# Mamba cascade with convolutional FFN, then attention and top-two expert mixture

A Trainium2 kernel in Tile, and a series of changes to it. Each change is traced through the code, then its result is given.

`layer0` takes group-norm statistics, then runs a seed Mamba over eight 512-column blocks for all four images at once, and two cascaded Mamba layers per image, followed by a merge and a convolutional feed-forward step that stores to the DRAM tile `td`. Each Mamba block is cut into four chunks of 128 columns, and in `chunk` the `front` of a lane runs two lanes ahead of its `back`. `layer1` reads `td`, computes q, k and v, runs four-head attention with a maximum-subtracted softmax, and ends with a top-two expert mixture per 512-column block. TensorE writes PSUM, VectorE and ScalarE read it, GpSimd works only on SBUF, and the DMAs are issued from the sync, scalar and gpsimd queues. The semaphores are generated from the recorded tile accesses, and a tile's slot is handed on only after all accesses to the earlier tile.

## The inputs

The reference program's inputs, by name, type and shape:

~~~text
x: float32 [4, 128, 64, 64]
L0_conv_seed_tok_w: float32 [8, 128]
L0_conv_seed_tok_b: float32 [8]
L0_conv_seed_detok_w: float32 [128, 8]
L0_conv_seed_detok_b: float32 [128]
L0_conv_sm_in_w: float32 [66, 8]
L0_conv_sm_in_b: float32 [66]
L0_conv_sm_conv_w: float32 [48, 3]
L0_conv_sm_conv_b: float32 [48]
L0_conv_sm_A_log: float32 [2]
L0_conv_sm_D: float32 [2]
L0_conv_sm_dt_bias: float32 [2]
L0_conv_sm_rms_w: float32 [16]
L0_conv_sm_out_w: float32 [8, 16]
L0_conv_cm_in_w: float32 [2, 196, 16]
L0_conv_cm_in_b: float32 [2, 196]
L0_conv_cm_conv_w: float32 [2, 160, 3]
L0_conv_cm_conv_b: float32 [2, 160]
L0_conv_cm_A_log: float32 [2, 4]
L0_conv_cm_D: float32 [2, 4]
L0_conv_cm_dt_bias: float32 [2, 4]
L0_conv_cm_rms_w: float32 [2, 32]
L0_conv_cm_out_w: float32 [2, 16, 32]
L0_conv_cross_W: float32 [8, 8]
L0_conv_norm1_w: float32 [128]
L0_conv_norm1_b: float32 [128]
L0_conv_norm2_w: float32 [128]
L0_conv_norm2_b: float32 [128]
L0_conv_fc1_w: float32 [256, 128]
L0_conv_fc1_b: float32 [256]
L0_conv_dw_w: float32 [256, 1, 3, 3]
L0_conv_dw_b: float32 [256]
L0_conv_fc2_w: float32 [128, 256]
L0_conv_fc2_b: float32 [128]
L0_conv_skip_scale: float32 [1]
L1_attn_Wq: float32 [128, 128]
L1_attn_bq: float32 [128]
L1_attn_Wk: float32 [128, 128]
L1_attn_bk: float32 [128]
L1_attn_Wv: float32 [128, 128]
L1_attn_bv: float32 [128]
L1_attn_gamma: float32 [128]
L1_attn_beta: float32 [128]
L1_attn_Wo: float32 [128, 128]
L1_attn_bo: float32 [128]
L1_ffn_router_w: float32 [128, 8]
L1_ffn_router_b: float32 [8]
L1_ffn_expert_w: float32 [8, 128, 128]
L1_ffn_expert_b: float32 [8, 128]
~~~

## The kernel

This version passes the check below.

~~~python
from contextlib import ExitStack
import numpy as np
import concourse.bass as bass
import concourse.tile as tile
from concourse import mybir
from concourse.masks import make_identity
F32 = mybir.dt.float32
BF16 = mybir.dt.bfloat16
U32 = mybir.dt.uint32
AF = mybir.ActivationFunctionType
ALU = mybir.AluOpType
AX = mybir.AxisListType
PSUM = bass.MemoryType.PSUM
NBATCH, C, IMG = 4, 128, 64
L = IMG * IMG
LB = 512
NBLK = L // LB
Q = 128
NCH = LB // Q
NHEAD, HD = 4, 32
NEXP = 8
NEG = -(2.0 ** 100)
class Spec:
    def __init__(self, nh, n, nl, row0, rows):
        self.nh, self.n, self.nl = nh, n, nl
        self.row0, self.rows = row0, rows
        self.ng = nl // 4
        self.np = nl // 2
        self.di = nh * 8
        self.iz = 0
        self.ix = self.iz + self.ng
        self.ib = self.ix + self.ng
        self.ic = self.ib + self.np
        self.io = self.ic + self.np
        self.idt = self.io + self.ng
        self.nw = self.idt + 1
SEED = Spec(nh=2, n=16, nl=4, row0=32, rows=8)
CASC = Spec(nh=4, n=64, nl=8, row0=16, rows=16)
MCOLS = ["bz", "bx", "bB", "bC", "wx0", "wx1", "wx2", "wB0", "wB1", "wB2", "wC0", "wC1",
         "wC2", "cx", "cB", "cC", "D", "rms", "bdt", "dtb", "alog"]
def pack_mamba(s, in_w, in_b, conv_w, conv_b, A_log, D, dt_bias, rms_w, out_w):
    di, n = s.di, s.n
    W = np.zeros((128, s.nw, 128), np.float32)
    cols = np.zeros((128, len(MCOLS)), np.float32)
    inT = in_w.T
    for lane in range(s.nl):
        r = slice(s.row0 * lane, s.row0 * lane + s.rows)
        g, j = lane // 4, lane % 4
        p, q = lane // 2, lane % 2
        hp = slice(32 * j, 32 * j + di)
        bc = slice(64 * q, 64 * q + n)
        W[r, s.iz + g, hp] = inT[:, :di]
        W[r, s.ix + g, hp] = inT[:, di:2 * di]
        W[r, s.ib + p, bc] = inT[:, 2 * di:2 * di + n]
        W[r, s.ic + p, bc] = inT[:, 2 * di + n:2 * di + 2 * n]
        W[hp, s.io + g, r] = out_w.T
        for dup in (0, 32):
            W[r, s.idt, dup + 4 * lane:dup + 4 * lane + s.nh] = inT[:, 2 * di + 2 * n:]
    def put(name, stride, v):
        for o in range(0, 128, stride):
            cols[o:o + len(v), MCOLS.index(name)] = v
    put("bz", 32, in_b[:di])
    for name, stride, o, w in (("x", 32, 0, di), ("B", 64, di, n), ("C", 64, di + n, n)):
        put("b" + name, stride, in_b[di + o:di + o + w])
        for k in range(3):
            put(f"w{name}{k}", stride, conv_w[o:o + w, k])
        put("c" + name, stride, conv_b[o:o + w])
    put("D", 32, np.repeat(D, 8))
    put("rms", 32, rms_w)
    put("bdt", 4, in_b[2 * di + 2 * n:])
    put("dtb", 4, dt_bias)
    put("alog", 4, A_log)
    return W.reshape(128, -1), cols
def cat(parts):
    at, where, arrays = 0, {}, []
    for name, a in parts:
        a = np.asarray(a, np.float32).reshape(a.shape[0], -1)
        if a.shape[0] < 128:
            a = np.concatenate([a, np.zeros((128 - a.shape[0], a.shape[1]), np.float32)])
        where[name] = (at, at + a.shape[1])
        arrays.append(a)
        at += a.shape[1]
    return np.ascontiguousarray(np.concatenate(arrays, 1)), where
def constants():
    part = np.arange(128)
    row = np.arange(32)
    lane, head = row // 4, row % 4
    hp_head = (part % 32) // 8
    parts = [
        ("avg", np.full((128, 128), 1.0 / 128)),
        ("grp", (part[:, None] // 4 == part[None] // 4) / 4.0),
        ("ms_seed", (part[:, None] // 32 == part[None] // 32) / 16.0),
        ("ms_casc", (part[:, None] // 32 == part[None] // 32) / 32.0),
        ("mix", (part[:, None] % 16 == np.arange(16)[None])),
        ("iota", np.tile(np.arange(NEXP), (128, NCH))),
        ("hm", head[:, None] == np.arange(4)[None]),
        ("reset", np.tile(np.arange(LB) % Q != 0, (64, 1))),
        ("nlm", np.concatenate([np.zeros((32, 8)), -1.0 * (lane[:, None] == np.arange(8)[None])])),
        ("rep0", (row[:, None] == 4 * (part // 32) + hp_head)),
        ("rep1", (row[:, None] == 4 * (4 + part // 32) + hp_head)),
    ]
    for name, s in (("seed", SEED), ("casc", CASC)):
        parts.append(("sel_" + name, lane[:, None] % 2 == part[None] // 64))
        pm = (lane[:, None, None] // 2 == np.arange(s.np)[:, None]) & (
            head[:, None, None] == np.arange(4)[None, None])
        parts.append(("pm_" + name, pm.reshape(32, -1)))
    rt = np.concatenate([np.zeros((32, 4)), head[:, None] == np.arange(4)[None]])
    lt = np.concatenate([lane[:, None] == np.arange(8)[None], np.zeros((32, 8))])
    return cat(parts), cat([("rt", np.repeat(rt, Q, 1)), ("lt", np.repeat(lt, Q, 1))])
def pack_inputs(a):
    def lk(name):
        return np.asarray(a["L0_conv_" + name])
    def at(name):
        return np.asarray(a["L1_attn_" + name])
    def fk(name):
        return np.asarray(a["L1_ffn_" + name])
    (const, wc), (init, wi) = constants()
    arrays = {"x": np.ascontiguousarray(np.asarray(a["x"]).reshape(NBATCH, C, L)),
              "const": const, "init": init}
    names = ("in_w", "in_b", "conv_w", "conv_b", "A_log", "D", "dt_bias", "rms_w", "out_w")
    arrays["w_seed"], arrays["c_seed"] = pack_mamba(SEED, *(lk("sm_" + n) for n in names))
    for i in range(2):
        arrays[f"w_casc{i}"], arrays[f"c_casc{i}"] = pack_mamba(CASC, *(lk("cm_" + n)[i] for n in names))
    tok = np.zeros((128, 32), np.float32)
    tok[:, :8] = lk("seed_tok_w").T
    tokb = np.zeros((4, 32), np.float32)
    tokb[:, :8] = lk("seed_tok_b")
    detok = np.zeros((4, 32, 128), np.float32)
    detok[:, :8] = lk("seed_detok_w").T
    arrays["pb"], wb = cat([
        ("tok", tok), ("tokb", tokb.reshape(128, 1)), ("detok", detok.reshape(128, 128)),
        ("detok_b", lk("seed_detok_b")[:, None]),
        ("cross", np.repeat(lk("cross_W"), 16, 0)),
        ("n1w", lk("norm1_w")[:, None]), ("n1b", lk("norm1_b")[:, None]),
        ("n2w", lk("norm2_w")[:, None]), ("n2b", lk("norm2_b")[:, None]),
        ("fc1", lk("fc1_w").T), ("fc1_b", lk("fc1_b").reshape(2, 128).T),
        ("dw", lk("dw_w").reshape(2, 128, 9).transpose(1, 0, 2)),
        ("dw_b", lk("dw_b").reshape(2, 128).T),
        ("fc2", lk("fc2_w").reshape(128, 2, 128).transpose(2, 1, 0)),
        ("fc2_b", lk("fc2_b")[:, None]),
        ("skip", np.repeat(lk("skip_scale")[:, None], 128, 0)),
    ])
    arrays["pc"], wcc = cat([
        ("wq", at("Wq")), ("wk", at("Wk")), ("wv", at("Wv")), ("wo", at("Wo")),
        ("bq", at("bq")[:, None]), ("bk", at("bk")[:, None]), ("bo", at("bo")[:, None]),
        ("bv", np.repeat(at("bv")[None], 128, 0)),
        ("gamma", at("gamma")[:, None]), ("beta", at("beta")[:, None]),
        ("rw", fk("router_w")), ("rb", np.repeat(fk("router_b")[None], 128, 0)),
        ("ew", fk("expert_w").transpose(1, 0, 2)),
        ("eb", fk("expert_b")),
    ])
    return arrays, {"const": wc, "init": wi, "pb": wb, "pc": wcc}
class Cols:
    def __init__(self, t, where):
        self.t, self.where = t, where
    def __call__(self, name, rows=None):
        lo, hi = self.where[name]
        return self.t[:, lo:hi] if rows is None else self.t[rows, lo:hi]
class Shared:
    def __init__(self, nc, const, ident, eps, init, fix):
        self.nc, self.const, self.ident, self.eps = nc, const, ident, eps
        self.ident16 = fix.tile([128, 128], BF16, name="ident16")
        nc.vector.tensor_copy(self.ident16, self.ident)
        self.mask = fix.tile([128, 4, Q], BF16, name="mask")
        nc.gpsimd.memset(self.mask, 0.0)
        nc.gpsimd.affine_select(out=self.mask, in_=self.mask, compare_op=ALU.is_ge, fill=NEG,
                                base=0, pattern=[[0, 4], [1, Q]], channel_multiplier=-1)
        self.RT, self.LT, self.XP = [], [], []
        for i in range(2):
            rt = fix.tile([64, 4, Q], F32, name=f"rt{i}")
            nc.gpsimd.tensor_copy(rt.rearrange("p a b -> p (a b)"), init("rt", slice(0, 64)))
            lt = fix.tile([64, 8, Q], F32, name=f"lt{i}")
            nc.gpsimd.tensor_copy(lt.rearrange("p a b -> p (a b)"), init("lt", slice(0, 64)))
            xp = fix.tile([128, 8, 160], F32, name=f"xp{i}")
            nc.gpsimd.memset(xp, 0.0)
            self.RT.append(rt)
            self.LT.append(lt)
            self.XP.append(xp)
        self.turn = 0
    def ps(self, name):
        return self.psw.tile([128, LB], F32, tag="w", name=name)
class Mamba:
    def __init__(self, sh, spec, name, w, cols, fix):
        self.sh, self.s, self.name = sh, spec, name
        nc = sh.nc
        self.kind = name[:4]
        self.W = fix.tile([128, spec.nw, 128], F32, name="W_" + name)
        nc.scalar.dma_start(out=self.W.rearrange("p a b -> p (a b)"), in_=w)
        self.cols = fix.tile([128, len(MCOLS)], F32, name="cols_" + name)
        nc.scalar.dma_start(out=self.cols, in_=cols)
        self.bdt = fix.tile([64, 1], F32, name="bdt_" + name)
        nc.vector.tensor_add(self.bdt, self.col("bdt", slice(0, 64)), self.col("dtb", slice(0, 64)))
        self.A = fix.tile([64, 1], F32, name="A_" + name)
        nc.scalar.activation(self.A, self.col("alog", slice(0, 64)), AF.Exp)
        nc.vector.tensor_scalar(self.A, self.A, -1.0, None, ALU.mult)
        ncv = spec.ng + 2 * spec.np
        self.halo = fix.tile([128, ncv, 2], F32, name="halo_" + name)
        self.state = None
    def col(self, name, rows=slice(0, 128)):
        i = MCOLS.index(name)
        return self.cols[rows, i:i + 1]
    def reset(self):
        nc, s = self.sh.nc, self.s
        nc.gpsimd.memset(self.halo, 0.0)
        self.state = self.sh.work.tile([128, s.np, 32], F32, tag="st_" + self.name, bufs=2,
                                       name="st0_" + self.name)
        nc.gpsimd.memset(self.state, 0.0)
    def block(self, xin):
        sh, s, nc = self.sh, self.s, self.sh.nc
        big, work = sh.big, sh.work
        xs = big.tile([128, 2, LB], F32, tag="xs", name="xs")
        zs = big.tile([128, 2, LB], F32, tag="zs", bufs=1, name="zs")
        Bc = big.tile([128, 4, LB], F32, tag="Bc", name="Bc")
        Cc = big.tile([128, 4, LB], F32, tag="Cc", name="Cc")
        ps = sh.ps("ps_dt")[0:64, :]
        nc.tensor.matmul(ps, lhsT=self.W[:, s.idt, 0:64], rhs=xin, start=True, stop=True)
        u = work.tile([64, LB], F32, tag="u", bufs=1, name="u")
        nc.vector.tensor_scalar(u, ps, self.bdt, 0.0, ALU.add, ALU.min)
        rl = work.tile([64, LB], F32, tag="rl", bufs=1, name="rl")
        nc.vector.tensor_scalar(rl, ps, self.bdt, 0.0, ALU.add, ALU.max)
        nc.gpsimd.tensor_sub(u, u, rl)
        nc.scalar.activation(u, u, AF.Exp)
        w1 = work.tile([64, LB], F32, tag="w1", bufs=1, name="w1")
        nc.vector.tensor_scalar(w1, u, 1.0, None, ALU.add)
        lw = work.tile([64, LB], F32, tag="lw", name="lw")
        nc.scalar.activation(lw, w1, AF.Ln)
        nc.vector.scalar_tensor_tensor(w1, w1, 1.0, u, ALU.subtract, ALU.subtract)
        nc.vector.tensor_sub(lw, lw, w1)
        nc.vector.tensor_add(lw, lw, rl)
        sd = lw
        nc.vector.tensor_scalar(rl, sd, self.A, None, ALU.mult)
        acs = work.tile([64, LB], F32, tag="acs", name="acs")
        nc.vector.tensor_tensor_scan(acs, sh.const("reset", slice(0, 64)), rl, 0.0, ALU.mult, ALU.add)
        acs3 = acs.rearrange("p (c q) -> p c q", q=Q)
        hi = slice(32, 64)
        u3 = u.rearrange("p (c q) -> p c q", q=Q)
        nc.vector.tensor_sub(u3[hi], acs3[hi, :, Q - 1:Q].to_broadcast([32, NCH, Q]), acs3[hi])
        nc.scalar.activation(u[hi], u[hi], AF.Exp)
        nc.vector.tensor_mul(sd[hi], sd[hi], u[hi])
        cde = work.tile([32, NCH], F32, tag="cde", name="cde")
        nc.scalar.activation(cde[:, :, None], acs3[0:32, :, Q - 1:Q], AF.Exp)
        npm = s.np * 4
        cdx = work.tile([32, NCH, npm], F32, tag=f"cdx{npm}", name="cdx")
        nc.gpsimd.tensor_mul(cdx, cde[:, :, None].to_broadcast([32, NCH, npm]),
                             sh.const("pm_" + self.kind, slice(0, 32))[:, None, :].to_broadcast([32, NCH, npm]))
        ps = sh.ps("ps_cd")[:, 0:NCH * npm]
        nc.tensor.matmul(ps, lhsT=sh.const("sel_" + self.kind, slice(0, 32)),
                         rhs=cdx.rearrange("p a b -> p (a b)"), start=True, stop=True)
        cd = work.tile([128, NCH, npm], F32, tag=f"cd{npm}", name="cd")
        nc.vector.tensor_copy(cd.rearrange("p a b -> p (a b)"), ps)
        pt = sh.pst.tile([128, NCH, 64], F32, tag="t", name="pt_sd")
        for c in range(NCH):
            nc.tensor.transpose(pt[:, c, :], sd[:, c * Q:(c + 1) * Q], sh.ident[0:64, 0:64])
        sdT = work.tile([128, NCH, 64], F32, tag="sdT", name="sdT")
        nc.vector.tensor_copy(sdT, pt)
        eA = big.tile([128, 2, LB], F32, tag="eA", bufs=1, name="eA")
        for g in range(s.ng):
            ps = sh.ps("ps_ea")
            nc.tensor.matmul(ps, lhsT=sh.const(f"rep{g}", slice(0, 32)), rhs=acs[0:32, :],
                             start=True, stop=True)
            nc.scalar.activation(eA[:, g, :], ps, AF.Exp)
        for g in range(s.ng):
            ps = sh.ps("ps_z")
            nc.tensor.matmul(ps, lhsT=self.W[:, s.iz + g, :], rhs=xin, start=True, stop=True)
            nc.scalar.activation(zs[:, g, :], ps, AF.Silu, bias=self.col("bz"))
        todo = [("x", s.ix + g, xs[:, g, :]) for g in range(s.ng)]
        for p in range(s.np):
            todo += [("B", s.ib + p, Bc[:, p, :]), ("C", s.ic + p, Cc[:, p, :])]
        for i, (kind, iw, out) in enumerate(todo):
            ps = sh.ps("ps_in")
            nc.tensor.matmul(ps, lhsT=self.W[:, iw, :], rhs=xin, start=True, stop=True)
            raw = work.tile([128, LB + 2], F32, tag="raw", bufs=3, name="raw")
            nc.scalar.activation(raw[:, 2:], ps, AF.Identity, bias=self.col("b" + kind))
            nc.gpsimd.tensor_copy(raw[:, 0:2], self.halo[:, i, :])
            nc.gpsimd.tensor_copy(self.halo[:, i, :], raw[:, LB:])
            nc.vector.tensor_scalar(out, raw[:, 0:LB], self.col(f"w{kind}0"), self.col("c" + kind),
                                    ALU.mult, ALU.add)
            nc.vector.scalar_tensor_tensor(out, raw[:, 1:LB + 1], self.col(f"w{kind}1"), out,
                                           ALU.mult, ALU.add)
            nc.vector.scalar_tensor_tensor(out, raw[:, 2:LB + 2], self.col(f"w{kind}2"), out,
                                           ALU.mult, ALU.add)
            nc.scalar.activation(out, out, AF.Silu)
        ysb = big.tile([128, 2, LB], F32, tag="ysb", bufs=1, name="ysb")
        for c in range(NCH):
            self.chunk(c, acs3, sdT, cd, eA, xs, Bc, Cc, ysb)
        for g in range(s.ng):
            y = ysb[:, g, :]
            nc.vector.scalar_tensor_tensor(y, xs[:, g, :], self.col("D"), y, ALU.mult, ALU.add)
            nc.gpsimd.tensor_mul(y, y, zs[:, g, :])
            sq = work.tile([128, LB], F32, tag="sq", name="sq")
            nc.scalar.activation(sq, y, AF.Square)
            ps = sh.ps("ps_ms")
            nc.tensor.matmul(ps, lhsT=sh.const("ms_" + self.kind), rhs=sq, start=True, stop=True)
            r = work.tile([128, LB], F32, tag="sq", name="rms_r")
            nc.scalar.activation(r, ps, AF.Ln, bias=sh.eps)
            nc.scalar.activation(r, r, AF.Exp, scale=-0.5)
            nc.vector.scalar_tensor_tensor(y, y, self.col("rms"), r, ALU.mult, ALU.mult)
        po = sh.ps("ps_out")
        for g in range(s.ng):
            nc.tensor.matmul(po, lhsT=self.W[:, s.io + g, :], rhs=ysb[:, g, :],
                             start=g == 0, stop=g == s.ng - 1)
        return po
    def chunk(self, c, acs3, sdT, cd, eA, xs, Bc, Cc, ysb):
        sh, s, nc = self.sh, self.s, self.sh.nc
        work = sh.work
        nh, nl, cs = s.nh, s.nl, slice(c * Q, (c + 1) * Q)
        rt, lt, xp = sh.RT[sh.turn % 2], sh.LT[sh.turn % 2], sh.XP[sh.turn % 2]
        sh.turn += 1
        nc.gpsimd.tensor_mul(
            rt[0:32, 0:nh, :], acs3[0:32, c:c + 1, :].to_broadcast([32, nh, Q]),
            sh.const("hm", slice(0, 32))[:, 0:nh, None].to_broadcast([32, nh, Q]))
        nc.gpsimd.tensor_mul(
            lt[32:64, 0:nl, :], acs3[32:64, c:c + 1, :].to_broadcast([32, nl, Q]),
            sh.const("nlm", slice(32, 64))[:, 0:nl, None].to_broadcast([32, nl, Q]))
        pt = sh.pst.tile([128, s.np, Q], F32, tag="t", name="pt_b")
        for p in range(s.np):
            nc.tensor.transpose(pt[:, p, :], Bc[:, p, cs], sh.ident)
        bT = work.tile([128, s.np, Q], F32, tag="bT", name="bT")
        nc.scalar.copy(bT, pt)
        pt = sh.pst.tile([128, nl, 4, 8], F32, tag="t", name="pt_x")
        for g in range(s.ng):
            nc.tensor.transpose(pt[:, 4 * g:4 * g + 4].rearrange("p a h d -> p (a h d)"),
                                xs[:, g, cs], sh.ident)
        dts = sdT[:, c, 0:4 * nl].rearrange("p (a h) -> p a h", h=4)
        dds = sdT[:, c, 32:32 + 4 * nl].rearrange("p (a h) -> p a h", h=4)
        x3 = pt.rearrange("p a h d -> p (a h) d")
        xd = work.tile([128, nl, 32], F32, tag="xd", name="xd")
        nc.vector.tensor_mul(xd.rearrange("p a (h d) -> p (a h) d", d=8), x3,
                             dds.rearrange("p a h -> p (a h)")[:, :, None].to_broadcast([128, 4 * nl, 8]))
        xp4 = xp.rearrange("p a (h q) -> p a h q", q=40)[:, 0:nl, :, 0:8]
        nc.vector.tensor_mul(xp4, pt, dts[:, :, :, None].to_broadcast([128, nl, 4, 8]))
        py = sh.psy.tile([128, 2, 2, Q], F32, tag="y", name="py")
        pst = sh.pss.tile([128, s.np, 32], F32, tag="s", name="pst")
        G, Ls = {}, {}
        def front(lane):
            p, q = lane // 2, lane % 2
            rows = slice(64 * q, 64 * q + 64)
            if p == 0:
                G[q] = sh.psg.tile([128, s.np, Q], F32, tag=f"g{q}", name="pg")
            ps = sh.ps("ps_d")[:, 0:nh * Q]
            nc.tensor.matmul(ps, lhsT=lt[:, lane, :], rhs=rt[:, 0:nh, :].rearrange("p a b -> p (a b)"),
                             start=True, stop=False)
            nc.tensor.matmul(ps, lhsT=sh.ident16,
                             rhs=sh.mask[:, 0:nh, :].rearrange("p a b -> p (a b)"),
                             start=False, stop=True)
            nc.tensor.matmul(G[q][:, p, :], lhsT=Bc[rows, p, cs], rhs=Cc[rows, p, cs],
                             start=True, stop=True)
            e = work.tile([128, 4, Q], F32, tag="e", bufs=4, name="e")
            nc.scalar.activation(e[:, 0:nh, :].rearrange("p a b -> p (a b)"), ps, AF.Exp)
            Ls[lane] = e
        def back(lane):
            g, j, p, q = lane // 4, lane % 4, lane // 2, lane % 2
            rows = slice(64 * q, 64 * q + 64)
            e = Ls.pop(lane)
            nc.vector.tensor_mul(e[:, 0:nh, :], e[:, 0:nh, :],
                                 G[q][:, p:p + 1, :].to_broadcast([128, nh, Q]))
            hp = slice(32 * j, 32 * j + 32)
            for h in range(nh):
                nc.tensor.matmul(py[hp, 0, g, :], lhsT=xp[:, lane, 32 * h:32 * h + 32], rhs=e[:, h, :],
                                 start=h == 0, stop=h == nh - 1)
            nc.tensor.matmul(py[hp, 1, g, :], lhsT=self.state[rows, p, :], rhs=Cc[rows, p, cs],
                             start=True, stop=True)
            nc.tensor.matmul(pst[rows, p, :], lhsT=bT[:, p, rows], rhs=xd[:, lane, :],
                             start=True, stop=True)
        ahead = 2
        for lane in range(nl + ahead):
            if lane < nl:
                front(lane)
            if lane >= ahead:
                back(lane - ahead)
        new = work.tile([128, s.np, 32], F32, tag="st_" + self.name, bufs=2, name="st_" + self.name)
        nc.vector.tensor_mul(new.rearrange("p a (h d) -> p (a h) d", d=8),
                             self.state.rearrange("p a (h d) -> p (a h) d", d=8),
                             cd[:, c, :, None].to_broadcast([128, s.np * 4, 8]))
        nc.vector.tensor_add(new, new, pst)
        self.state = new
        yc = ysb[:, 0:s.ng, cs]
        nc.vector.tensor_mul(yc, py[:, 1, 0:s.ng, :], eA[:, 0:s.ng, cs])
        nc.vector.tensor_add(yc, yc, py[:, 0, 0:s.ng, :])
def rsqrt(nc, out, in_, eps):
    nc.scalar.activation(out, in_, AF.Ln, bias=eps)
    nc.scalar.activation(out, out, AF.Exp, scale=-0.5)
def layer_norm(nc, pool, ps, avg, out, x, eps, tag):
    pm = ps("ps_mean")
    nc.tensor.matmul(pm, lhsT=avg, rhs=x, start=True, stop=True)
    nc.vector.tensor_sub(out, x, pm)
    r = pool.tile([128, LB], F32, tag=tag, name="ln_r")
    nc.scalar.activation(r, out, AF.Square)
    pv = ps("ps_var")
    nc.tensor.matmul(pv, lhsT=avg, rhs=r, start=True, stop=True)
    r = pool.tile([128, LB], F32, tag=tag, name="ln_r")
    rsqrt(nc, r, pv, eps)
    nc.vector.tensor_mul(out, out, r)
    return r, pv
def group_norm(nc, const, fix, tmp, ps, x, eps):
    mean = fix.tile([128, NBATCH], F32, name="gn_mean")
    var = fix.tile([128, NBATCH], F32, name="gn_var")
    for b in range(NBATCH):
        xb = tmp.tile([128, L], F32, tag="gnx", name="gnx")
        (nc.sync if b % 2 == 0 else nc.scalar).dma_start(out=xb, in_=x[b])
        st = tmp.tile([128, NBLK, 6], F32, tag="bn", name="bn")
        for k in range(NBLK):
            nc.vector.bn_stats(st[:, k, :], xb[:, k * LB:(k + 1) * LB])
        mv = tmp.tile([128, 2], F32, tag="mv", name="mv")
        nc.vector.bn_aggr(mv, st)
        nc.vector.tensor_copy(mean[:, b:b + 1], mv[:, 0:1])
        nc.vector.tensor_copy(var[:, b:b + 1], mv[:, 1:2])
    pm = ps("ps_gm")[:, 0:NBATCH]
    nc.tensor.matmul(pm, lhsT=const("grp"), rhs=mean, start=True, stop=True)
    shift = fix.tile([128, NBATCH], F32, name="gn_shift")
    nc.vector.tensor_copy(shift, pm)
    nc.vector.tensor_sub(mean, mean, shift)
    nc.vector.tensor_mul(mean, mean, mean)
    nc.vector.tensor_add(var, var, mean)
    pv = ps("ps_gv")[:, 0:NBATCH]
    nc.tensor.matmul(pv, lhsT=const("grp"), rhs=var, start=True, stop=True)
    scale = fix.tile([128, NBATCH], F32, name="gn_scale")
    rsqrt(nc, scale, pv, eps)
    nc.vector.scalar_tensor_tensor(shift, shift, -1.0, scale, ALU.mult, ALU.mult)
    return scale, shift
def blk(k):
    return slice(k * LB, (k + 1) * LB)
def layer0(tc, T, td, const, ident, eps, where, batches):
    nc = tc.nc
    with ExitStack() as ctx:
        fix = ctx.enter_context(tc.tile_pool(name="fix0", bufs=1))
        psw = ctx.enter_context(tc.tile_pool(name="psw", bufs=3, space=PSUM))
        def ps(name):
            return psw.tile([128, LB], F32, tag="w", name=name)
        pbt = fix.tile(list(T["pb"].shape), F32, name="pb")
        nc.gpsimd.dma_start(out=pbt, in_=T["pb"])
        P = Cols(pbt, where["pb"])
        gf = fix.tile([128, L], F32, name="gf")
        with tc.tile_pool(name="gn", bufs=2) as tmp:
            init = tmp.tile(list(T["init"].shape), F32, name="init")
            nc.gpsimd.dma_start(out=init, in_=T["init"])
            sh = Shared(nc, const, ident, eps, Cols(init, where["init"]), fix)
            scale, shift = group_norm(nc, const, fix, tmp, ps, T["x"], eps)
        h1 = [fix.tile([128, 10, 66], F32, name=f"h1_{i}") for i in range(2)]
        for t in h1:
            nc.gpsimd.memset(t, 0.0)
        ws = fix.tile([128, 8], F32, name="ws")
        m = fix.tile([128, 1], F32, name="ws_m")
        nc.vector.tensor_reduce(m, P("cross"), AX.X, ALU.max, negate=True)
        s = fix.tile([128, 1], F32, name="ws_s")
        nc.scalar.activation(ws, P("cross"), AF.Exp, bias=m, accum_out=s)
        nc.vector.reciprocal(s, s)
        nc.vector.tensor_scalar(ws, ws, s, None, ALU.mult)
        wmix = fix.tile([128, 8, 16], F32, name="wmix")
        nc.vector.tensor_mul(wmix, ws[:, :, None].to_broadcast([128, 8, 16]),
                             const("mix")[:, None, :].to_broadcast([128, 8, 16]))
        bias2 = fix.tile([128, 1], F32, name="bias2")
        nc.vector.tensor_add(bias2, P("n2b"), P("detok_b"))
        work = ctx.enter_context(tc.tile_pool(name="work", bufs=2))
        big = ctx.enter_context(tc.tile_pool(name="big", bufs=2))
        sh.work, sh.big, sh.ps = work, big, ps
        for name in ("psg", "pst", "psy", "pss"):
            setattr(sh, name, ctx.enter_context(tc.tile_pool(name=name, bufs=1, space=PSUM)))
        def load(b, k):
            xin = work.tile([128, LB], F32, tag="xin", bufs=3, name="xin")
            nc.sync.dma_start(out=xin, in_=T["x"][b, :, blk(k)])
            return xin
        def normed(b, k):
            xin = load(b, k)
            xg = work.tile([128, LB], F32, tag="xg", name="xg")
            nc.vector.tensor_scalar(xg, xin, scale[:, b:b + 1], shift[:, b:b + 1], ALU.mult, ALU.add)
            return xin, xg
        with tc.tile_pool(name="wseed", bufs=1) as wfix:
            seed = Mamba(sh, SEED, "seed", T["w_seed"], T["c_seed"], wfix)
            seed.reset()
            for k in range(NBLK):
                pg = ps("ps_tok")
                for b in range(NBATCH):
                    _, xg = normed(b, k)
                    nc.tensor.matmul(pg[32 * b:32 * b + 32, :], lhsT=P("tok"), rhs=xg,
                                     start=True, stop=True)
                g = work.tile([128, LB], F32, tag="x0", name="g")
                nc.scalar.activation(g, pg, AF.Identity, bias=P("tokb"))
                po = seed.block(g)
                nc.vector.tensor_add(gf[:, blk(k)], po, g)
        wfix = ctx.enter_context(tc.tile_pool(name="wcasc", bufs=1))
        layers = [Mamba(sh, CASC, f"casc{i}", T[f"w_casc{i}"], T[f"c_casc{i}"], wfix)
                  for i in range(2)]
        for b in batches:
            for m in layers:
                m.reset()
            sums = work.tile([128, NBLK], F32, tag="sums", name="sums")
            outs = []
            for k in range(NBLK):
                _, xg = normed(b, k)
                xn = work.tile([128, LB], F32, tag="x0", name="xn")
                layer_norm(nc, work, ps, const("avg"), xn, xg, eps, "sq")
                nc.vector.tensor_scalar(xn, xn, P("n1w"), P("n1b"), ALU.mult, ALU.add)
                po = layers[0].block(xn)
                x1 = work.tile([128, LB], F32, tag="x1", name="x1")
                nc.scalar.copy(x1, po)
                po = layers[1].block(x1)
                ys = work.tile([128, LB], F32, tag="ys", bufs=9, name="ys")
                nc.vector.scalar_tensor_tensor(ys, xn, P("skip"), po, ALU.mult, ALU.add,
                                               accum_out=sums[:, k:k + 1])
                outs.append(ys)
            tot = work.tile([128, 1], F32, tag="tot", name="tot")
            nc.vector.tensor_reduce(tot, sums, AX.X, ALU.add)
            pg = ps("ps_mix")[:, 0:1]
            nc.tensor.matmul(pg, lhsT=wmix.rearrange("p a b -> p (a b)"), rhs=tot, start=True, stop=True)
            gmix = work.tile([128, 1], F32, tag="gmix", name="gmix")
            nc.vector.tensor_scalar(gmix, pg, 1.0 / L, None, ALU.mult)
            def merge(k):
                y = outs[k]
                nc.vector.tensor_scalar(y, y, gmix, None, ALU.add)
                layer_norm(nc, work, ps, const("avg"), y, y, eps, "sq")
                pd = ps("ps_det")
                nc.tensor.matmul(pd, lhsT=P("detok", slice(32 * b, 32 * b + 8)),
                                 rhs=gf[32 * b:32 * b + 8, blk(k)], start=True, stop=True)
                nc.vector.scalar_tensor_tensor(y, y, P("n2w"), pd, ALU.mult, ALU.add)
                _, xg = normed(b, k)
                nc.vector.scalar_tensor_tensor(y, y, bias2, xg, ALU.add, ALU.add)
            def ffn(k):
                w1 = P("fc1").rearrange("p (g o) -> p g o", g=2)
                acts = []
                for g in range(2):
                    h = h1[g]
                    if k == 0:
                        nc.gpsimd.memset(h[:, 0, :], 0.0)
                    if k == NBLK - 1:
                        nc.gpsimd.memset(h[:, 9, :], 0.0)
                    ph = ps("ps_h")
                    nc.tensor.matmul(ph, lhsT=w1[:, g, :], rhs=outs[k], start=True, stop=True)
                    nc.scalar.activation(h[:, 1:9, 1:65], ph.rearrange("p (r w) -> p r w", w=IMG),
                                         AF.Identity, bias=P("fc1_b")[:, g:g + 1])
                    for row, src, at in ((0, k - 1, LB - IMG), (9, k + 1, 0)):
                        if not 0 <= src < NBLK:
                            continue
                        ph = ps("ps_hh")[:, 0:IMG]
                        nc.tensor.matmul(ph, lhsT=w1[:, g, :], rhs=outs[src][:, at:at + IMG],
                                         start=True, stop=True)
                        nc.scalar.activation(h[:, row, 1:65], ph, AF.Identity,
                                             bias=P("fc1_b")[:, g:g + 1])
                    acc = work.tile([128, LB], F32, tag="acc", name="acc")
                    a3 = acc.rearrange("p (r w) -> p r w", w=IMG)
                    for i in range(9):
                        tap = h[:, i // 3:i // 3 + 8, i % 3:i % 3 + IMG]
                        w = P("dw")[:, 9 * g + i:9 * g + i + 1]
                        if i == 0:
                            nc.vector.tensor_scalar(a3, tap, w, P("dw_b")[:, g:g + 1], ALU.mult, ALU.add)
                        else:
                            nc.vector.scalar_tensor_tensor(a3, tap, w, a3, ALU.mult, ALU.add)
                    nc.scalar.activation(acc, acc, AF.Gelu_apprx_tanh)
                    acts.append(acc)
                pf = ps("ps_f")
                for g in range(2):
                    nc.tensor.matmul(pf, lhsT=P("fc2")[:, 128 * g:128 * g + 128], rhs=acts[g],
                                     start=g == 0, stop=g == 1)
                xin = load(b, k)
                t = work.tile([128, LB], F32, tag="xg", name="t")
                nc.vector.scalar_tensor_tensor(t, pf, P("fc2_b"), outs[k], ALU.add, ALU.add)
                nc.gpsimd.tensor_add(t, t, xin)
                nc.sync.dma_start(out=td[b, :, blk(k)], in_=t)
            for k in range(NBLK + 1):
                if k < NBLK:
                    merge(k)
                if k > 0:
                    ffn(k - 1)
def layer1(tc, T, td, const, ident, eps, where, out, batches):
    nc = tc.nc
    NQT = L // 128
    with ExitStack() as ctx:
        fix = ctx.enter_context(tc.tile_pool(name="fix1", bufs=1))
        res = ctx.enter_context(tc.tile_pool(name="res", bufs=1))
        work = ctx.enter_context(tc.tile_pool(name="work1", bufs=2))
        pss = ctx.enter_context(tc.tile_pool(name="ps_s", bufs=4, space=PSUM))
        pst = ctx.enter_context(tc.tile_pool(name="ps_t", bufs=2, space=PSUM))
        psx = ctx.enter_context(tc.tile_pool(name="ps_x", bufs=1, space=PSUM))
        psm = ctx.enter_context(tc.tile_pool(name="ps_m", bufs=1, space=PSUM))
        def ps(name):
            return psm.tile([128, LB], F32, tag="m", name=name)
        def pswide(name):
            return pss.tile([128, LB], F32, tag="s", name=name)
        pct = fix.tile(list(T["pc"].shape), F32, name="pc")
        nc.scalar.dma_start(out=pct, in_=T["pc"])
        P = Cols(pct, where["pc"])
        eps6 = fix.tile([128, 1], F32, name="eps6")
        nc.gpsimd.memset(eps6, 1e-6)
        nc.scalar.preload_act_table_set("natural_log_exp_and_others")
        qscale = 1.0 / float(np.sqrt(np.float32(HD)))
        for b in batches:
            t = res.tile([128, L], F32, tag="t", name="t")
            qT = res.tile([128, L], F32, tag="qT", name="qT")
            kT = res.tile([128, L], F32, tag="kT", name="kT")
            V = res.tile([128, NQT, 128], F32, tag="V", name="V")
            for k in range(NBLK):
                tk = t[:, blk(k)]
                nc.sync.dma_start(out=tk, in_=td[b, :, blk(k)])
                xl = work.tile([128, LB], F32, tag="xl", name="xl")
                r, pv = layer_norm(nc, work, pswide, const("avg"), xl, tk, eps, "r")
                v = work.tile([128, LB], F32, tag="v", name="v")
                nc.vector.tensor_mul(v, r, pv)
                nc.vector.tensor_mul(v, v, r)
                rsqrt(nc, v, v, eps6)
                nc.vector.tensor_mul(v, v, xl)
                nc.vector.tensor_scalar(v, v, P("gamma"), P("beta"), ALU.mult, ALU.add)
                nc.gpsimd.tensor_add(tk, tk, xl)
                pq = pswide("ps_q")
                nc.tensor.matmul(pq, lhsT=P("wq"), rhs=v, start=True, stop=True)
                nc.vector.tensor_scalar(qT[:, blk(k)], pq, P("bq"), qscale, ALU.add, ALU.mult)
                pk = pswide("ps_k")
                nc.tensor.matmul(pk, lhsT=P("wk"), rhs=v, start=True, stop=True)
                nc.scalar.activation(kT[:, blk(k)], pk, AF.Identity, bias=P("bk"))
                pvv = pswide("ps_v")
                for i in range(4):
                    nc.tensor.matmul(pvv[:, 128 * i:128 * i + 128], lhsT=v[:, 128 * i:128 * i + 128],
                                     rhs=P("wv"), start=True, stop=True)
                nc.vector.tensor_add(V[:, 4 * k:4 * k + 4, :], pvv.rearrange("p (i c) -> p i c", i=4),
                                     P("bv")[:, None, :].to_broadcast([128, 4, 128]))
            den = res.tile([128, NQT, NHEAD], F32, tag="den", name="den")
            S, ctxs = {}, {}
            def scores(qt, pair):
                qs = slice(128 * qt, 128 * qt + 128)
                heads = (2 * pair, 2 * pair + 1)
                mx = {}
                for h in heads:
                    S[qt, h] = work.tile([128, L], F32, tag="S", bufs=4, name="S")
                    mx[h] = work.tile([128, NBLK], F32, tag="mx", bufs=4, name="mx")
                for kb in range(NBLK):
                    for h in heads:
                        hd = slice(HD * h, HD * h + HD)
                        p = pswide("ps_s")
                        nc.tensor.matmul(p, lhsT=qT[hd, qs], rhs=kT[hd, blk(kb)], start=True, stop=True)
                        nc.vector.tensor_scalar(S[qt, h][:, blk(kb)], p, 1.0, None, ALU.mult, ALU.max,
                                                accum_out=mx[h][:, kb:kb + 1])
                for h in heads:
                    nm = work.tile([128, 1], F32, tag="nm", bufs=4, name="nm")
                    nc.vector.tensor_reduce(nm, mx[h], AX.X, ALU.max, negate=True)
                    nc.scalar.activation(S[qt, h], S[qt, h], AF.Exp, bias=nm,
                                         accum_out=den[:, qt, h:h + 1])
            def context(qt, pair):
                for h in (2 * pair, 2 * pair + 1):
                    s = S.pop((qt, h))
                    hd = slice(HD * h, HD * h + HD)
                    pc = ctxs[qt // 4][hd, 128 * (qt % 4):128 * (qt % 4) + 128]
                    for kg in range(NBLK):
                        pt = pst.tile([128, 4, 128], F32, tag="t", name="pt")
                        for i in range(4):
                            at = LB * kg + 128 * i
                            nc.tensor.transpose(pt[:, i, :], s[:, at:at + 128], ident)
                        e = work.tile([128, 4, 128], F32, tag="e", bufs=3, name="e")
                        if kg % 8 in (1, 4, 6):
                            nc.scalar.copy(e, pt)
                        else:
                            nc.vector.tensor_copy(e, pt)
                        for i in range(4):
                            kc = 4 * kg + i
                            nc.tensor.matmul(pc, lhsT=V[:, kc, hd], rhs=e[:, i, :],
                                             start=kc == 0, stop=kc == NQT - 1)
            def tail(k):
                rd = work.tile([128, 4, NHEAD], F32, tag="rd", name="rd")
                nc.vector.reciprocal(rd, den[:, 4 * k:4 * k + 4, :])
                pr = ps("ps_rd")
                for i in range(4):
                    rb = work.tile([128, NHEAD, HD], F32, tag="rb", name="rb")
                    nc.vector.tensor_copy(rb, rd[:, i, :, None].to_broadcast([128, NHEAD, HD]))
                    nc.tensor.matmul(pr[:, 128 * i:128 * i + 128], lhsT=rb.rearrange("p h d -> p (h d)"),
                                     rhs=ident, start=True, stop=True)
                cx = work.tile([128, LB], F32, tag="cx", name="cx")
                nc.scalar.copy(cx, pr)
                nc.vector.tensor_mul(cx, cx, ctxs.pop(k))
                po = ps("ps_o")
                nc.tensor.matmul(po, lhsT=P("wo"), rhs=cx, start=True, stop=True)
                tk = t[:, blk(k)]
                nc.vector.scalar_tensor_tensor(tk, po, P("bo"), tk, ALU.add, ALU.add)
                xl = work.tile([128, LB], F32, tag="xl", name="xl2")
                layer_norm(nc, work, ps, const("avg"), xl, tk, eps, "r")
                pl = ps("ps_l")[:, 0:4 * NEXP]
                for i in range(4):
                    nc.tensor.matmul(pl[:, NEXP * i:NEXP * (i + 1)], lhsT=xl[:, 128 * i:128 * i + 128],
                                     rhs=P("rw"), start=True, stop=True)
                lg = work.tile([128, 4, NEXP], F32, tag="lg", name="lg")
                nc.vector.tensor_add(lg, pl.rearrange("p (i e) -> p i e", i=4),
                                     P("rb")[:, None, :].to_broadcast([128, 4, NEXP]))
                top = work.tile([128, 4, 8], F32, tag="top", name="top")
                idx = work.tile([128, 4, 8], U32, tag="idx", name="idx")
                for i in range(4):
                    nc.vector.max(top[:, i, :], lg[:, i, :])
                    nc.vector.max_index(idx[:, i, :], top[:, i, :], lg[:, i, :])
                idf = work.tile([128, 4, 8], F32, tag="idf", name="idf")
                nc.vector.tensor_copy(idf, idx)
                g = work.tile([128, 4, 2], F32, tag="gate", name="gate")
                nc.vector.tensor_sub(g[:, :, 1:2], top[:, :, 1:2], top[:, :, 0:1])
                nc.scalar.activation(g[:, :, 1:2], g[:, :, 1:2], AF.Exp)
                nc.vector.tensor_scalar(g[:, :, 0:1], g[:, :, 1:2], 1.0, None, ALU.add)
                nc.vector.reciprocal(g[:, :, 0:1], g[:, :, 0:1])
                nc.vector.tensor_mul(g[:, :, 1:2], g[:, :, 1:2], g[:, :, 0:1])
                w = work.tile([128, 2, 4, NEXP], F32, tag="w", name="w")
                iota = const("iota").rearrange("p (i e) -> p i e", i=4)
                for j in range(2):
                    nc.vector.tensor_tensor(w[:, j], iota, idf[:, :, j:j + 1].to_broadcast([128, 4, NEXP]),
                                            ALU.is_equal)
                    nc.vector.tensor_mul(w[:, j], w[:, j], g[:, :, j:j + 1].to_broadcast([128, 4, NEXP]))
                nc.vector.tensor_add(w[:, 0], w[:, 0], w[:, 1])
                pw = ps("ps_w")
                for i in range(4):
                    nc.tensor.transpose(pw[0:NEXP, 128 * i:128 * i + 128], w[:, 0, i, :], ident)
                wT = work.tile([NEXP, LB], F32, tag="wT", name="wT")
                nc.scalar.copy(wT, pw[0:NEXP, :])
                pf = ps("ps_f")
                ew = P("ew").rearrange("p (e c) -> p e c", e=NEXP)
                for i in range(4):
                    tok = slice(128 * i, 128 * i + 128)
                    acc = work.tile([128, 128], F32, tag="acc", name="acc")
                    for half in range(2):
                        pe = pswide("ps_e").rearrange("p (e c) -> p e c", e=4)
                        nc.tensor.matmul(pe.rearrange("p e c -> p (e c)"), lhsT=xl[:, tok],
                                         rhs=ew[:, 4 * half:4 * half + 4, :].rearrange("p e c -> p (e c)"),
                                         start=True, stop=True)
                        for j in range(4):
                            e = 4 * half + j
                            we = w[:, 0, i, e:e + 1]
                            if e == 0:
                                nc.vector.tensor_scalar(acc, pe[:, j, :], we, None, ALU.mult)
                            else:
                                nc.vector.scalar_tensor_tensor(acc, pe[:, j, :], we, acc, ALU.mult, ALU.add)
                    nc.tensor.matmul(pf[:, tok], lhsT=P("eb", slice(0, NEXP)), rhs=wT[:, tok],
                                     start=True, stop=False)
                    nc.tensor.matmul(pf[:, tok], lhsT=acc, rhs=ident, start=False, stop=True)
                o = work.tile([128, LB], F32, tag="o", name="o")
                nc.vector.tensor_add(o, pf, tk)
                nc.sync.dma_start(out=out[b, :, blk(k)], in_=o)
            units = [(qt, pair) for qt in range(NQT) for pair in range(2)]
            for i in range(len(units) + 1):
                if i < len(units):
                    scores(*units[i])
                if i > 0:
                    qt, pair = units[i - 1]
                    if qt % 4 == 0 and pair == 0:
                        ctxs[qt // 4] = psx.tile([128, LB], F32, tag="x", name="ctx")
                    context(qt, pair)
                    if qt % 4 == 3 and pair == 1:
                        tail(qt // 4)
def emit(tc, T, where, out, batches=range(NBATCH), layers=(0, 1), td=None):
    nc = tc.nc
    with ExitStack() as ctx:
        cp = ctx.enter_context(tc.tile_pool(name="const", bufs=1))
        ct = cp.tile(list(T["const"].shape), F32, name="const_sb")
        nc.gpsimd.dma_start(out=ct, in_=T["const"])
        const = Cols(ct, where["const"])
        ident = cp.tile([128, 128], F32, name="ident")
        make_identity(nc, ident)
        eps = cp.tile([128, 1], F32, name="eps")
        nc.gpsimd.memset(eps, 1e-5)
        if td is None:
            dram = ctx.enter_context(tc.tile_pool(name="dram", bufs=1, space=bass.MemoryType.DRAM))
            td = dram.tile([NBATCH, C, L], F32, name="td")
        if 0 in layers:
            layer0(tc, T, td, const, ident, eps, where, batches)
        if 1 in layers:
            layer1(tc, T, td, const, ident, eps, where, out, batches)
def kernel(**inputs):
    import concourse.bacc as bacc
    from concourse.bass_utils import run_bass_kernel_spmd
    nc = bacc.Bacc("TRN2", target_bir_lowering=False, num_devices=1)
    arrays, where = pack_inputs(inputs)
    T = {k: nc.dram_tensor(f"in_{k}", v.shape, F32, kind="ExternalInput").ap() for k, v in arrays.items()}
    out = nc.dram_tensor("out_0", (NBATCH, C, L), F32, kind="ExternalOutput").ap()
    with tile.TileContext(nc) as tc:
        emit(tc, T, where, out)
    r = run_bass_kernel_spmd(nc, [{f"in_{k}": v for k, v in arrays.items()}], core_ids=[0])
    return r.results[0]["out_0"].reshape(NBATCH, C, IMG, IMG)
~~~

## The check

Each version is built for the chip and then run in the instruction-level simulator with its race detector on. The run must end, and the outputs must be finite and agree with the reference within bounds. A version can fail by a data race (a PSUM bank conflict among them), a semaphore race, a deadlock, NaN or inf, wrong values, a read of memory that it has not written, or a refusal by the build. The simulator fills memory that was never written with NaN and refuses most reads of bytes that still belong to an earlier tile. Tile gives a tile its slot at its first write; tiles of one tag take their slots in the order in which the code first writes them, while other ready work may be reordered; a deadlock over slots is found when the kernel is built.

## Change 1, to the kernel above

~~~diff
--- before.py
+++ after.py
@@ -21,11 +21,13 @@
 NEXP = 8
 NEG = -(2.0 ** 100)
 class Spec:
-    def __init__(self, nh, n, nl, row0, rows):
+    def __init__(self, nh, n, nl, row0, rows, per_tile):
         self.nh, self.n, self.nl = nh, n, nl
         self.row0, self.rows = row0, rows
         self.ng = nl // 4
-        self.np = nl // 2
+        self.per_tile = per_tile
+        self.np = nl // per_tile
+        self.stride = 128 // per_tile
         self.di = nh * 8
         self.iz = 0
         self.ix = self.iz + self.ng
@@ -34,8 +36,8 @@
         self.io = self.ic + self.np
         self.idt = self.io + self.ng
         self.nw = self.idt + 1
-SEED = Spec(nh=2, n=16, nl=4, row0=32, rows=8)
-CASC = Spec(nh=4, n=64, nl=8, row0=16, rows=16)
+SEED = Spec(nh=2, n=16, nl=4, row0=32, rows=8, per_tile=4)
+CASC = Spec(nh=4, n=64, nl=8, row0=16, rows=16, per_tile=2)
 MCOLS = ["bz", "bx", "bB", "bC", "wx0", "wx1", "wx2", "wB0", "wB1", "wB2", "wC0", "wC1",
          "wC2", "cx", "cB", "cC", "D", "rms", "bdt", "dtb", "alog"]
 def pack_mamba(s, in_w, in_b, conv_w, conv_b, A_log, D, dt_bias, rms_w, out_w):
@@ -46,9 +48,9 @@
     for lane in range(s.nl):
         r = slice(s.row0 * lane, s.row0 * lane + s.rows)
         g, j = lane // 4, lane % 4
-        p, q = lane // 2, lane % 2
+        p, q = lane // s.per_tile, lane % s.per_tile
         hp = slice(32 * j, 32 * j + di)
-        bc = slice(64 * q, 64 * q + n)
+        bc = slice(s.stride * q, s.stride * q + n)
         W[r, s.iz + g, hp] = inT[:, :di]
         W[r, s.ix + g, hp] = inT[:, di:2 * di]
         W[r, s.ib + p, bc] = inT[:, 2 * di:2 * di + n]
@@ -60,7 +62,7 @@
         for o in range(0, 128, stride):
             cols[o:o + len(v), MCOLS.index(name)] = v
     put("bz", 32, in_b[:di])
-    for name, stride, o, w in (("x", 32, 0, di), ("B", 64, di, n), ("C", 64, di + n, n)):
+    for name, stride, o, w in (("x", 32, 0, di), ("B", s.stride, di, n), ("C", s.stride, di + n, n)):
         put("b" + name, stride, in_b[di + o:di + o + w])
         for k in range(3):
             put(f"w{name}{k}", stride, conv_w[o:o + w, k])
@@ -100,8 +102,8 @@
         ("rep1", (row[:, None] == 4 * (4 + part // 32) + hp_head)),
     ]
     for name, s in (("seed", SEED), ("casc", CASC)):
-        parts.append(("sel_" + name, lane[:, None] % 2 == part[None] // 64))
-        pm = (lane[:, None, None] // 2 == np.arange(s.np)[:, None]) & (
+        parts.append(("sel_" + name, lane[:, None] % s.per_tile == part[None] // s.stride))
+        pm = (lane[:, None, None] // s.per_tile == np.arange(s.np)[:, None]) & (
             head[:, None, None] == np.arange(4)[None, None])
         parts.append(("pm_" + name, pm.reshape(32, -1)))
     rt = np.concatenate([np.zeros((32, 4)), head[:, None] == np.arange(4)[None]])
@@ -333,27 +335,27 @@
         pst = sh.pss.tile([128, s.np, 32], F32, tag="s", name="pst")
         G, Ls = {}, {}
         def front(lane):
-            p, q = lane // 2, lane % 2
-            rows = slice(64 * q, 64 * q + 64)
-            if p == 0:
-                G[q] = sh.psg.tile([128, s.np, Q], F32, tag=f"g{q}", name="pg")
+            j, p, o = lane % 4, lane // s.per_tile, s.stride * (lane % s.per_tile)
+            rows = slice(o, o + min(s.stride, 64))
+            if j == 0:
+                G[lane // 4] = sh.psg.tile([128, 4, Q], F32, tag="g", name="pg")
             ps = sh.ps("ps_d")[:, 0:nh * Q]
             nc.tensor.matmul(ps, lhsT=lt[:, lane, :], rhs=rt[:, 0:nh, :].rearrange("p a b -> p (a b)"),
                              start=True, stop=False)
             nc.tensor.matmul(ps, lhsT=sh.ident16,
                              rhs=sh.mask[:, 0:nh, :].rearrange("p a b -> p (a b)"),
                              start=False, stop=True)
-            nc.tensor.matmul(G[q][:, p, :], lhsT=Bc[rows, p, cs], rhs=Cc[rows, p, cs],
+            nc.tensor.matmul(G[lane // 4][:, j, :], lhsT=Bc[rows, p, cs], rhs=Cc[rows, p, cs],
                              start=True, stop=True)
             e = work.tile([128, 4, Q], F32, tag="e", bufs=4, name="e")
             nc.scalar.activation(e[:, 0:nh, :].rearrange("p a b -> p (a b)"), ps, AF.Exp)
             Ls[lane] = e
         def back(lane):
-            g, j, p, q = lane // 4, lane % 4, lane // 2, lane % 2
-            rows = slice(64 * q, 64 * q + 64)
+            g, j, p, o = lane // 4, lane % 4, lane // s.per_tile, s.stride * (lane % s.per_tile)
+            rows = slice(o, o + s.stride)
             e = Ls.pop(lane)
             nc.vector.tensor_mul(e[:, 0:nh, :], e[:, 0:nh, :],
-                                 G[q][:, p:p + 1, :].to_broadcast([128, nh, Q]))
+                                 G[g][:, j:j + 1, :].to_broadcast([128, nh, Q]))
             hp = slice(32 * j, 32 * j + 32)
             for h in range(nh):
                 nc.tensor.matmul(py[hp, 0, g, :], lhsT=xp[:, lane, 32 * h:32 * h + 32], rhs=e[:, h, :],
@@ -424,7 +426,7 @@
     nc = tc.nc
     with ExitStack() as ctx:
         fix = ctx.enter_context(tc.tile_pool(name="fix0", bufs=1))
-        psw = ctx.enter_context(tc.tile_pool(name="psw", bufs=3, space=PSUM))
+        psw = ctx.enter_context(tc.tile_pool(name="psw", bufs=4, space=PSUM))
         def ps(name):
             return psw.tile([128, LB], F32, tag="w", name=name)
         pbt = fix.tile(list(T["pb"].shape), F32, name="pb")
@@ -581,7 +583,6 @@
         P = Cols(pct, where["pc"])
         eps6 = fix.tile([128, 1], F32, name="eps6")
         nc.gpsimd.memset(eps6, 1e-6)
-        nc.scalar.preload_act_table_set("natural_log_exp_and_others")
         qscale = 1.0 / float(np.sqrt(np.float32(HD)))
         for b in batches:
             t = res.tile([128, L], F32, tag="t", name="t")
~~~

The change packs four seed lanes per tile, gathers each four lanes' products in one `G` tile under a single tag, raises `psw` to four buffers and drops the table preload. Two things are to be checked: whether matmuls from different row slices may write one `G` bank without colliding, and whether the `g` slot is released by reads in `back` that do not wait on the next `G` tile.

With `per_tile=4` the seed's `s.stride` is 32, so `front` slices `rows` at 0, 32, 64 and 96. The tile `[128, 4, Q]` takes 4 x 128 x 4 = 2,048 bytes, one whole bank. Lane 0 writes columns 0-127 of it from row tile 0, and lane 1 writes columns 128-255 from row tile 32, both over all 128 partitions. Tile gives two TensorE writes to one tile queue order only, and lane 1's `ps_d` matmuls write another tile, so Tile adds no wait for lane 0's product. The Trainium skill, "PSUM — Partial Sum Buffer", states that two row tiles of one tiling mode writing one bank and quadrant collide and that software must order them. PE overlaps such tiles, so issue order gives no protection.

In the cascade, `G[1]` takes the `g` slot after `back(2)` and `back(3)` read `G[0]`. Those reads need only `e` and `G[0]`, so no circle forms. Cascade lanes at rows 0 and 64 share a bank too, but the seed runs first, and its lanes 0 and 1 already race.

Verdict: it fails with a data race.

Result: the version failed with a data race.

~~~text
PsumBankConflict: PSUM bank conflict (core 0): PE WRITE(pg_342) and the earlier PE WRITE(pg_342) both use PSUM bank 4, partitions 0-31, and nothing orders them: the earlier instruction is PE instruction #37 and engine PE is only synchronized with PE instructions through #33. PSUM collision: two Tensor Engine matmuls from different row tiles (stationary operands at SBUF partitions 0 and 32, tiling mode 32x128) write the same PSUM bank quadrant (partitions 0-127 and 0-127) without ordering. The PE array runs different row tiles of one tiling mode concurrently; on trn2 this is NRT error 1004 (PSUM_COLLISION) at 4 or more fp32 columns per matmul and silently wrong sums at 1-2 columns. Order the two with a semaphore wait, or put them on different banks. (neuron-cc's scheduler fences such pairs, in a pass concourse does not run; Tile serializes the accesses to each PSUM bank.)
[cut]
~~~

## Change 2, to the kernel above

~~~diff
--- before.py
+++ after.py
@@ -424,7 +424,7 @@
     nc = tc.nc
     with ExitStack() as ctx:
         fix = ctx.enter_context(tc.tile_pool(name="fix0", bufs=1))
-        psw = ctx.enter_context(tc.tile_pool(name="psw", bufs=3, space=PSUM))
+        psw = ctx.enter_context(tc.tile_pool(name="psw", bufs=4, space=PSUM))
         def ps(name):
             return psw.tile([128, LB], F32, tag="w", name=name)
         pbt = fix.tile(list(T["pb"].shape), F32, name="pb")
@@ -581,7 +581,6 @@
         P = Cols(pct, where["pc"])
         eps6 = fix.tile([128, 1], F32, name="eps6")
         nc.gpsimd.memset(eps6, 1e-6)
-        nc.scalar.preload_act_table_set("natural_log_exp_and_others")
         qscale = 1.0 / float(np.sqrt(np.float32(HD)))
         for b in batches:
             t = res.tile([128, L], F32, tag="t", name="t")
~~~

The change raises the `psw` pool of `layer0` from three buffers to four and removes the activation-table preload from `layer1`. Two things are to be checked: whether the banks of `psw`, `psg`, `pst`, `psy` and `pss` that are held together fit in PSUM, and whether every activation in `layer1` still runs with its function's table loaded.

PSUM has 8 banks of 2 KiB per partition, and every PSUM slot is padded to a whole bank. `psw` now has four slots of `[128, LB]` in F32, 512 x 4 = 2,048 bytes each, so it takes 4 banks and stays open through `layer0`. The loop over `("psg", "pst", "psy", "pss")` then opens four more pools with `bufs=1`. `psg` carries two tags, `g0` and `g1`, each up to 4 x 128 x 4 = 2,048 bytes, so it takes 2 banks. `pst` has the tag `t` and takes 1, and `psy` holds `[128, 2, 2, Q]` and takes 1. That is 4 + 2 + 1 + 1 = 8. `pss` holds only `[128, s.np, 32]`, 512 bytes at most, but needs a ninth bank.

The activations of `layer1` are `Square`, `Ln`, `Exp`, `Identity` and plain copies. The build puts a table load before each activation that needs one, so the dropped preload leaves none without its table. The pools of `layer0` alone exceed PSUM, and `pss` cannot be placed.

Verdict: the build refuses it.

Result: the version was refused by the build.

~~~text
ValueError: Not enough space for pool "pss" with 2 kb per partition, max_allocated=0 in MemoryType.PSUM. There was 0 banks left
  Pool allocated at kernel.py:458
  line 764, in kernel: emit(tc, T, where, out)
  line 740, in emit: with ExitStack() as ctx:
~~~

## Change 3, to the kernel above

This one passes the check and is taken as given; later changes start from it.

~~~diff
--- before.py
+++ after.py
@@ -21,11 +21,13 @@
 NEXP = 8
 NEG = -(2.0 ** 100)
 class Spec:
-    def __init__(self, nh, n, nl, row0, rows):
+    def __init__(self, nh, n, nl, row0, rows, per_tile):
         self.nh, self.n, self.nl = nh, n, nl
         self.row0, self.rows = row0, rows
         self.ng = nl // 4
-        self.np = nl // 2
+        self.per_tile = per_tile
+        self.np = nl // per_tile
+        self.stride = 128 // per_tile
         self.di = nh * 8
         self.iz = 0
         self.ix = self.iz + self.ng
@@ -34,8 +36,8 @@
         self.io = self.ic + self.np
         self.idt = self.io + self.ng
         self.nw = self.idt + 1
-SEED = Spec(nh=2, n=16, nl=4, row0=32, rows=8)
-CASC = Spec(nh=4, n=64, nl=8, row0=16, rows=16)
+SEED = Spec(nh=2, n=16, nl=4, row0=32, rows=8, per_tile=2)
+CASC = Spec(nh=4, n=64, nl=8, row0=16, rows=16, per_tile=2)
 MCOLS = ["bz", "bx", "bB", "bC", "wx0", "wx1", "wx2", "wB0", "wB1", "wB2", "wC0", "wC1",
          "wC2", "cx", "cB", "cC", "D", "rms", "bdt", "dtb", "alog"]
 def pack_mamba(s, in_w, in_b, conv_w, conv_b, A_log, D, dt_bias, rms_w, out_w):
@@ -46,9 +48,9 @@
     for lane in range(s.nl):
         r = slice(s.row0 * lane, s.row0 * lane + s.rows)
         g, j = lane // 4, lane % 4
-        p, q = lane // 2, lane % 2
+        p, q = lane // s.per_tile, lane % s.per_tile
         hp = slice(32 * j, 32 * j + di)
-        bc = slice(64 * q, 64 * q + n)
+        bc = slice(s.stride * q, s.stride * q + n)
         W[r, s.iz + g, hp] = inT[:, :di]
         W[r, s.ix + g, hp] = inT[:, di:2 * di]
         W[r, s.ib + p, bc] = inT[:, 2 * di:2 * di + n]
@@ -60,7 +62,7 @@
         for o in range(0, 128, stride):
             cols[o:o + len(v), MCOLS.index(name)] = v
     put("bz", 32, in_b[:di])
-    for name, stride, o, w in (("x", 32, 0, di), ("B", 64, di, n), ("C", 64, di + n, n)):
+    for name, stride, o, w in (("x", 32, 0, di), ("B", s.stride, di, n), ("C", s.stride, di + n, n)):
         put("b" + name, stride, in_b[di + o:di + o + w])
         for k in range(3):
             put(f"w{name}{k}", stride, conv_w[o:o + w, k])
@@ -100,8 +102,8 @@
         ("rep1", (row[:, None] == 4 * (4 + part // 32) + hp_head)),
     ]
     for name, s in (("seed", SEED), ("casc", CASC)):
-        parts.append(("sel_" + name, lane[:, None] % 2 == part[None] // 64))
-        pm = (lane[:, None, None] // 2 == np.arange(s.np)[:, None]) & (
+        parts.append(("sel_" + name, lane[:, None] % s.per_tile == part[None] // s.stride))
+        pm = (lane[:, None, None] // s.per_tile == np.arange(s.np)[:, None]) & (
             head[:, None, None] == np.arange(4)[None, None])
         parts.append(("pm_" + name, pm.reshape(32, -1)))
     rt = np.concatenate([np.zeros((32, 4)), head[:, None] == np.arange(4)[None]])
@@ -581,7 +583,6 @@
         P = Cols(pct, where["pc"])
         eps6 = fix.tile([128, 1], F32, name="eps6")
         nc.gpsimd.memset(eps6, 1e-6)
-        nc.scalar.preload_act_table_set("natural_log_exp_and_others")
         qscale = 1.0 / float(np.sqrt(np.float32(HD)))
         for b in batches:
             t = res.tile([128, L], F32, tag="t", name="t")
~~~

## Change 4, on top of change 3

~~~diff
--- before.py
+++ after.py
@@ -228,8 +228,8 @@
         nc.scalar.activation(lw, w1, AF.Ln)
         nc.vector.scalar_tensor_tensor(w1, w1, 1.0, u, ALU.subtract, ALU.subtract)
         nc.vector.tensor_sub(lw, lw, w1)
-        nc.vector.tensor_add(lw, lw, rl)
-        sd = lw
+        sd = work.tile([64, LB], F32, tag="sd", name="sd")
+        nc.vector.tensor_add(sd, lw, rl)
         nc.vector.tensor_scalar(rl, sd, self.A, None, ALU.mult)
         acs = work.tile([64, LB], F32, tag="acs", name="acs")
         nc.vector.tensor_tensor_scan(acs, sh.const("reset", slice(0, 64)), rl, 0.0, ALU.mult, ALU.add)
~~~

The change writes the sum of `lw` and `rl` into a new `work` tile `sd` instead of back into `lw`. Two things are to be checked: whether the added `sd` slots fit in SBUF beside the other pools open in `layer0`, and whether every later reader, from the scaling by `self.A` to the transposes into `pt`, takes `sd` with both row halves as intended.

`sd` is `[64, LB]` in F32, 2,048 bytes per partition, and `work` has `bufs=2`, so the new tag costs 4,096 bytes. With slots padded to 32 bytes, the constants take about 7,040 bytes and `fix0` 49,120, of which `gf` is 16,384. The `work` tags of the version it starts from sum to 86,368, among them nine `ys` slots of 2,048 and four `e` slots, and now reach 90,464. `big` takes 53,248. Together they hold 199,872 bytes. The Trainium skill, "SBUF — State Buffer", gives about 208 KiB usable, 212,992 bytes, which leaves about 13,120. `wseed` needs 4,320 and fits, and is closed again. In `wcasc` each cascade layer takes 7,680 for `W` and 256 for its padded small tiles, so the two need 15,872 bytes.

The add fills all 64 rows of `sd`. The scaling by `self.A`, the multiply on `sd[hi]` and the transposes all name `sd`, so the values are right. The pool `wcasc` has no room.

Verdict: the build refuses it.

Result: the version was refused by the build.

~~~text
ValueError: Not enough space for pool "wcasc" with 15.5 kb per partition, max_allocated=0 in MemoryType.SB. There was 12.65625 kb per partition left
  Pool allocated at kernel.py:483
  line 766, in kernel: emit(tc, T, where, out)
  line 742, in emit: with ExitStack() as ctx:
~~~

## Change 5, on top of change 3

~~~diff
--- before.py
+++ after.py
@@ -426,7 +426,7 @@
     nc = tc.nc
     with ExitStack() as ctx:
         fix = ctx.enter_context(tc.tile_pool(name="fix0", bufs=1))
-        psw = ctx.enter_context(tc.tile_pool(name="psw", bufs=3, space=PSUM))
+        psw = ctx.enter_context(tc.tile_pool(name="psw", bufs=4, space=PSUM))
         def ps(name):
             return psw.tile([128, LB], F32, tag="w", name=name)
         pbt = fix.tile(list(T["pb"].shape), F32, name="pb")
~~~

The change raises the `psw` pool of `layer0` from three buffers to four and leaves the other PSUM pools as they are. Two things are to be checked: whether `psw`, both tags of `psg`, and `pst`, `psy` and `pss` together stay within the PSUM banks, and whether each `w` tile, such as `ps_out`, has had its last read before its slot is reused.

`psw` is the first PSUM pool opened and stays open through `layer0`. Its tag `w` is `[128, LB]` in F32, 2,048 bytes, one bank per slot, so four buffers take 4 banks. `psg` has the tags `g0` and `g1`, because `front` names them by `q`. In the version it starts from `s.np` is 4 for the cascade, so each is 4 x 128 x 4 = 2,048 bytes, and `psg` takes 2 banks. `pst` takes 1 for its tag `t`, and `psy` takes 1 for `[128, 2, 2, Q]`. The sum is 4 + 2 + 1 + 1 = 8, which is all of PSUM's 8 banks. `pss`, opened last in the loop, holds `[128, s.np, 32]`, 512 bytes, and is padded to one whole bank, the ninth.

`ps_out` is returned as `po` and read by `nc.vector.tensor_add(gf[:, blk(k)], po, g)`, `nc.scalar.copy(x1, po)` or the `ys` line. A slot passes on only after every access to its tile, so a longer rotation endangers no reader. The space for `pss` does not exist, and the build ends there.

Verdict: the build refuses it.

Result: the version was refused by the build.

~~~text
ValueError: Not enough space for pool "pss" with 2 kb per partition, max_allocated=0 in MemoryType.PSUM. There was 0 banks left
  Pool allocated at kernel.py:460
  line 766, in kernel: emit(tc, T, where, out)
  line 742, in emit: with ExitStack() as ctx:
~~~
